# A change to a kernel

A Trainium2 kernel in raw Bass. Each change is traced through the code before it is run; then its result is given, and at the end why.

## The inputs

The reference program's inputs, by name, type and shape:

~~~text
L0_attn_x: float32 [2, 1024, 512]
L0_attn_Wq: float32 [512, 512]
L0_attn_bq: float32 [512]
L0_attn_Wk: float32 [512, 512]
L0_attn_bk: float32 [512]
L0_attn_Wv: float32 [512, 512]
L0_attn_bv: float32 [512]
L0_attn_Wo: float32 [512, 512]
L0_attn_bo: float32 [512]
L0_ffn_gate_w: float32 [1792, 512]
L0_ffn_gate_su: float32 [1792, 4]
L0_ffn_gate_sv: float32 [4, 512]
L0_ffn_up_w: float32 [1792, 512]
L0_ffn_up_su: float32 [1792, 4]
L0_ffn_up_sv: float32 [4, 512]
L0_ffn_down_w: float32 [512, 1792]
L0_ffn_down_su: float32 [512, 4]
L0_ffn_down_sv: float32 [4, 1792]
L1_attn_in_proj_w: float32 [10304, 512]
L1_attn_conv_weight: float32 [6144, 4]
L1_attn_conv_bias: float32 [6144]
L1_attn_dt_bias: float32 [64]
L1_attn_A_log: float32 [64]
L1_attn_D: float32 [64]
L1_attn_norm_weight: float32 [4096]
L1_attn_out_proj_w: float32 [512, 4096]
L1_ffn_w_gate_up: float32 [2752, 512]
L1_ffn_w_down: float32 [512, 1376]
~~~

## The kernel

This version passes the check below. Parts that the changes do not touch are left out, as marked.

~~~python
from contextlib import ExitStack
import concourse.bass as bass
from concourse import mybir
ALU = mybir.AluOpType
ACT = mybir.ActivationFunctionType
AX = mybir.AxisListType
F32 = mybir.dt.float32
F32R = mybir.dt.float32r
BF16 = mybir.dt.bfloat16
B, L, D = 2, 1024, 512
P = 128
TT = L // P
KT = D // P
HALF = 512
EPS = 1e-5
NEG = -1e30
AH, HD = 32, 16
QUAD = 4
NQ = AH // QUAD
VW = HD + 1
ROWS = 3 * HD
NF0 = 1792 // P
NF1 = (1376 + P - 1) // P
RANK = 4
MH, MP, MN, MG, MK = 64, 64, 128, 8, 4
HPG = MH // MG
GI = HPG * MP
XT = GI // P
CT = XT + 2
UNITS = 2 * MG
CPH = HALF // P
PROJ_AT = [(0, 1), (2,), (3, 4), (5,)]
SPLIT_AT = {1: (0, 1), 2: (2,), 3: (3, 4), 4: (5,)}
W_PER_G = CT + KT + XT
PROJ_PER_B = 2 * CT * MG
START = 1
ATT, PROJ, FFN0, STEPS_DT, MAMBA, FFN1, PHASES = range(7)
POST, PRE = range(2)
def build(nc, x, w_attn, qk_bias, bv, bo, w_ffn0, lr0, lr0_const, w_ffn1,
          w_mamba, w_dt, conv_par, dt_bias, a_log, d_skip, out):
    ctx = ExitStack()
    with ctx:
        def sb(name, shape, dt=F32, stack=ctx):
            return stack.enter_context(nc.sbuf_tensor(name, shape, dt))
        def sem(name):
            return ctx.enter_context(nc.semaphore(name))
        banks = ctx.enter_context(nc.psum_tensor("banks", [P, 8, HALF], F32))
        bank = [banks[:, i, :] for i in range(8)]
        X = sb("X", [P, TT, D])
        Y = sb("Y", [P, TT, D])
# ... lines 51 to 55 left out
        after = sb("after", [P, P])
# ... lines 57 to 64 left out
        shift = sb("shift", [P, 2, TT])
        with ExitStack() as s:
            xn = sb("xn", [P, 2, D], stack=s)
        with ExitStack() as s:
            V = sb("V", [P, TT, AH, VW], stack=s)
            with ExitStack() as s2:
                stack_q = [sb("stack_q0", [P, QUAD, L], F32R, stack=s2)]
                stack_k = [sb("stack_k0", [P, QUAD, L], F32R, stack=s2)]
# ... lines 73 to 84 left out
                rsum = sb("rsum", [P, CPH, QUAD], stack=s2)
                with ExitStack() as s3:
                    wv_raw = sb("wv_raw", [P, KT, D], stack=s3)
                    wv_hi = sb("wv_hi", [P, KT, D], F32R, stack=s3)
                    wv_lo = sb("wv_lo", [P, KT, D], F32R, stack=s3)
                    bv_sb = sb("bv_sb", [P, D], stack=s3)
                with ExitStack() as s3:
                    stack_q.append(sb("stack_q1", [P, QUAD, L], F32R, stack=s3))
                    stack_k.append(sb("stack_k1", [P, QUAD, L], F32R, stack=s3))
        with ExitStack() as s:
            sb("under_values", [P, TT, AH, VW], stack=s)
            wo_raw = sb("wo_raw", [P, KT, D], stack=s)
            wo_hi = sb("wo_hi", [P, KT, D], F32R, stack=s)
            wo_lo = sb("wo_lo", [P, KT, D], F32R, stack=s)
            bo_sb = sb("bo_sb", [P, D], stack=s)
        with ExitStack() as s:
            sb("under_xn_2", [P, 2, D], stack=s)
            f_raw = [sb(f"f_raw{i}", [P, 3, D], stack=s) for i in range(2)]
            f_hi = [sb(f"f_hi{i}", [P, 3, D], F32R, stack=s) for i in range(2)]
            f_lo = [sb(f"f_lo{i}", [P, 3, D], F32R, stack=s) for i in range(2)]
            f_lr = [sb(f"f_lr{i}", [RANK, 3 * P], stack=s) for i in range(2)]
            f_lrc = sb("f_lrc", [RANK, 3 * D], stack=s)
            sg = sb("sg", [P, 2, HALF], stack=s)
            hf = sb("hf", [P, 2, HALF], stack=s)
            h_hi = [sb(f"h_hi{i}", [P, L], F32R, stack=s) for i in range(2)]
            h_lo = [sb(f"h_lo{i}", [P, L], F32R, stack=s) for i in range(2)]
        with ExitStack() as s:
            EC, WE, ED, DTH, AHI, ALO = range(6)
            tab = sb("tab", [P, 6, TT, MH], stack=s)
            d_half = sb("d_half", [P, MH], stack=s)
            with ExitStack() as s2:
                m_raw = sb("m_raw", [P, 2, D], stack=s2)
                wx_hi = sb("wx_hi", [P, CT, D], F32R, stack=s2)
                wx_lo = sb("wx_lo", [P, CT, D], F32R, stack=s2)
                wg_hi = sb("wg_hi", [P, KT, D], F32R, stack=s2)
                wg_lo = sb("wg_lo", [P, KT, D], F32R, stack=s2)
                wy_hi = sb("wy_hi", [P, XT, D], F32R, stack=s2)
# ... lines 122 to 127 left out
                conv = [sb(f"conv{i}", [P, HALF], stack=s2) for i in range(2)]
                with ExitStack() as s3:
                    wdt_raw = sb("wdt_raw", [P, KT, MH], stack=s3)
                    wdt_hi = sb("wdt_hi", [P, KT, MH], F32R, stack=s3)
# ... lines 132 to 166 left out
        wv_in, wv_ready, v_used = sem("wv_in"), sem("wv_ready"), sem("v_used")
        wo_in, wo_ready, at_done, at_hi, at_free, o_done, o_free = (
            sem(n) for n in ("wo_in", "wo_ready", "at_done", "at_hi", "at_free", "o_done", "o_free"))
        wqk_in, wqk_ready, wqk_used = sem("wqk_in"), sem("wqk_ready"), sem("wqk_used")
        ring_done, ring_free = sem("ring_done"), sem("ring_free")
        part_hi_ready, part_lo_ready = sem("part_hi_ready"), sem("part_lo_ready")
        stacked = [sem("stacked0"), sem("stacked1")]
        ones_rows = sem("ones_rows")
        mx_ready, mask_built = sem("mx_ready"), sem("mask_built")
        mt_ready, mt_in = sem("mt_ready"), sem("mt_in")
        st_done = [sem("st_done0"), sem("st_done1")]
        exp_done = [sem("exp_done0"), sem("exp_done1")]
        masked = [sem("masked0"), sem("masked1")]
        pv_done, ot_ready, o_zero = sem("pv_done"), sem("ot_ready"), sem("o_zero")
        F = [{n: sem(f"{n}_{i}") for n in (
            "raw_in0", "raw_in1", "lr_const", "lr_done", "weff", "w_ready", "g_done", "u_done", "sg_done",
            "hf_done", "hi_done", "h_ready", "dn_done", "dn_used", "y_zero")}
            for i in range(2)]
        dt_turned_mm, dt_turned_ready = sem("dt_turned_mm"), sem("dt_turned_ready")
        dt_w_in, dt_w_ready, dt_mm, dt_sum, dt_soft, dt_a, dt_cs, dt_exp = (
            sem(n) for n in ("dt_w_in", "dt_w_ready", "dt_mm", "dt_sum", "dt_soft", "dt_a", "dt_cs", "dt_exp"))
        m_raw_in = [sem("m_raw_in0"), sem("m_raw_in1")]
        m_hi, m_split, cpar_in = sem("m_hi"), sem("m_split"), sem("cpar_in")
        gt_ready, m_zero = sem("gt_ready"), sem("m_zero")
        proj_done, gate_done = sem("proj_done"), sem("gate_done")
        pre_ready, conv_ready, cth_ready, xbc_ready = (
            sem(n) for n in ("pre_ready", "conv_ready", "cth_ready", "xbc_ready"))
        gate_th, gate_used = sem("gate_th"), sem("gate_used")
        xtr_done, x_tm_ready = sem("xtr_done"), sem("x_tm_ready")
        bc_done, bc_ready = sem("bc_done"), sem("bc_ready")
        au_ready, d_done, decay_ready, m_ready = (sem(n) for n in ("au_ready", "d_done", "decay_ready", "m_ready"))
# ... lines 198 to 208 left out
        def held(eng, semaphore, value):
            eng.wait_ge(semaphore, value)
            eng.sem_inc(held_waits, 1)
        def leave(eng, b, phase):
            eng.drain().then_inc(phase_end, 1)
        def enter(eng, b, phase):
            held(eng, phase_end, START + b * (5 * PHASES) + 5 * phase)
        STEPS = [(s, j) for s in range(2) for j in range(CPH * (s + 1))]
        PIECES = [(h, i, s, min((i + 1) * P - s * HALF, HALF), s == i // CPH)
                  for h in range(QUAD) for i in range(TT) for s in range(i // CPH + 1)]
        NS, NP = len(STEPS), len(PIECES)
        RING = 4 * (NQ // 2) + TT + NQ * (NP + 3)
        RING_BANKS = (4, 5, 7)
        STACKED = 16 * 6 * QUAD
        AHEAD = 6
# ... lines 224 to 258 left out
        ORDER = list(attention_order())
        def m_uses(last):
            uses = []
            for c in range(TT):
                s = c // CPH
                if not (last and s == 1):
                    uses += [("proj", s * CT + ft) for ft in PROJ_AT[c % CPH]]
                uses.append(("gate", c))
            return uses
        @block.sync
        def _(sp):
            sp.wait_ge(consts_ready, 1)
            with sp.Fori(0, B) as b:
                for h in range(2):
                    own = slice(h * CPH, (h + 1) * CPH)
                    held(sp, out_done[h], START + b * 16)
                    sp.dma_start(X[:, own, :], x[b].rearrange("(t p) d -> p t d", p=P)[:, own, :]
                                 ).then_inc(x_in[h], 16)
                enter(sp, b, ATT)
                def load_qk(f):
                    if f > 0:
                        held(sp, wqk_ready, b * 8 + 2 * f)
                        held(sp, part_lo_ready, b * 16 + 4 * f)
                    sp.dma_start(wqk_raw[:], w_attn[KT + 2 * f:KT + 2 * f + 2].rearrange("n p c -> p n c")
                                 ).then_inc(wqk_in, 16)
                    sp.dma_start(qk_b[:], qk_bias[f]).then_inc(wqk_in, 16)
                def stack(t):
# ... lines 286 to 290 left out
                    for h in range(QUAD):
                        src = slice(HD * (QUAD * par + h), HD * (QUAD * par + h + 1))
                        for dst, which, parts in ((stack_q[f % 2], 0, (part_hi, part_hi, part_lo)),
                                                  (stack_k[f % 2], 1, (part_hi, part_lo, part_hi))):
# ... lines 295 to 298 left out
                def put_maxima(t):
                    held(sp, mt_ready, b * NQ + t + 1)
                    for r, part in ((0, mt_hi), (1, mt_lo)):
                        at = 64 * (t % 2) + ROWS + r
                        sp.dma_start(stack_q[t // 2 % 2][at:at + 1, :, :].bitcast(F32),
                                     part[:].bitcast(F32)).then_inc(mt_in, 16)
                def ones_in(buf):
                    for row in (ROWS, ROWS + 1, 64 + ROWS, 64 + ROWS + 1):
                        sp.dma_start(stack_k[buf][row:row + 1, :, :].bitcast(F32), ones[0:QUAD * TT, :]
                                     ).then_inc(ones_rows, 16)
# ... lines 309 to 332 left out
                held(sp, pv_done, b * (NQ * NS) + (NQ - 2) * NS)
                sp.dma_start(wo_raw[:], w_attn[3 * KT:4 * KT].rearrange("n p c -> p n c")).then_inc(wo_in, 16)
                sp.dma_start(bo_sb[:], bo).then_inc(wo_in, 16)
                leave(sp, b, ATT)
                enter(sp, b, PROJ)
                leave(sp, b, PROJ)
                enter(sp, b, FFN0)
                def ffn_loads(i, w, n, lowrank):
                    f = F[i]
                    def load(p, par, first):
                        t = p * 2 + par
                        if not first:
                            held(sp, f["w_ready"], (b * n + t) * 3 - 3)
                        sp.dma_start(f_raw[par][:], w[t].rearrange("m p c -> p m c")).then_inc(f[f"raw_in{par}"], 16)
                        if lowrank:
                            sp.dma_start(f_lr[par][:], lr0[t]).then_inc(f[f"raw_in{par}"], 16)
                    load(0, 0, True)
                    load(0, 1, True)
                    with sp.Fori(1, n // 2) as p:
                        for par in range(2):
                            load(p, par, False)
                    if n % 2:
                        load(n // 2, 0, False)
                sp.dma_start(f_lrc[:], lr0_const).then_inc(F[0]["lr_const"], 16)
                ffn_loads(0, w_ffn0, NF0, True)
                leave(sp, b, FFN0)
                enter(sp, b, STEPS_DT)
                for dst, src in ((wdt_raw[:], w_dt), (dtb[:], dt_bias), (alog[:], a_log), (dsk[:], d_skip)):
                    sp.dma_start(dst, src).then_inc(dt_w_in, 16)
                leave(sp, b, STEPS_DT)
                def m_load(g, at, use, first=False):
                    if not first:
                        held(sp, m_split, b * (MG * W_PER_G) + use - 1)
                    sp.dma_start(m_raw[:, at % 2, :], w_mamba[g, at]).then_inc(m_raw_in[at % 2], 16)
                sp.dma_start(cpar[:], conv_par[0]).then_inc(cpar_in, 16)
                for n in range(CT):
                    m_load(0, n, n, n < 2)
                def m_group(g, last):
                    for n in range(CT, W_PER_G):
                        m_load(g, n, g * W_PER_G + n)
                    if not last:
                        for n in range(CT - 1):
                            m_load(g + 1, n, g * W_PER_G + (W_PER_G + n))
                        held(sp, conv_ready, b * PROJ_PER_B + g * (2 * CT) + 2 * CT)
                        held(sp, m_split, b * (MG * W_PER_G) + g * W_PER_G + W_PER_G)
                        sp.dma_start(cpar[:], conv_par[g + 1]).then_inc(cpar_in, 16)
                        m_load(g + 1, CT - 1, g * W_PER_G + (W_PER_G + CT - 1))
                with sp.Fori(0, MG - 1) as g:
                    m_group(g, False)
                m_group(MG - 1, True)
# ... lines 383 to 386 left out
                for h in range(2):
                    own = slice(h * CPH, (h + 1) * CPH)
                    held(sp, x_added, (b * 4 + 3) * TT + (h + 1) * CPH)
                    sp.dma_start(out[b].rearrange("(t p) d -> p t d", p=P)[:, own, :], X[:, own, :]
# ... lines 391 to 394 left out
        def _(pe):
            pe.wait_ge(consts_ready, 1)
            def three(dst, a_hi, a_lo, w_hi, w_lo, kt, first, last):
                pe.matmul(dst, a_hi(kt), w_hi(kt), start=first, stop=False)
                pe.matmul(dst, a_lo(kt), w_hi(kt), start=False, stop=False)
                return pe.matmul(dst, a_hi(kt), w_lo(kt), start=False, stop=last)
            def tokens(dst, i, w_hi, w_lo, cols=None):
                tok = slice(i * P, (i + 1) * P)
                for kt in range(KT):
                    r = three(dst, lambda k: xhi[:, k, tok], lambda k: xlo[:, k, tok],
                              lambda k: w_hi[:, k, :], lambda k: w_lo[:, k, :], kt, kt == 0, kt == KT - 1)
                return r
            def features(dst, w_hi, w_lo, s):
                tok = slice(s * HALF, (s + 1) * HALF)
                for kt in range(KT):
                    r = three(dst, lambda k: w_hi[:, k * P:(k + 1) * P], lambda k: w_lo[:, k * P:(k + 1) * P],
                              lambda k: xhi[:, k, tok], lambda k: xlo[:, k, tok], kt, kt == 0, kt == KT - 1)
                return r
            def norm_turn(e):
                for i in range(TT):
                    pe.wait_ge(xn_ready, e * TT + i + 1)
                    if i >= 2:
                        pe.wait_ge(xt_free, e * TT + i - 1)
                    for k in range(KT):
                        r = pe.transpose(bank[i % 2][:, k * P:(k + 1) * P], xn[:, i % 2, k * P:(k + 1) * P],
                                         ident[:])
                    r.then_inc(xt_done, 1)
                pe.wait_ge(xt_free, e * TT + TT)
            def ffn(b, i, n, lowrank):
                f = F[i]
                def factor(p, par, m, first=False):
                    t = p * 2 + par
                    if m == 0:
                        pe.wait_ge(f[f"raw_in{par}"], (b * ((n + 1 - par) // 2) + p) * 32 + 32)
                    dst = bank[4 + (3 * par + m) % 2]
                    if not (first and m < 2):
                        pe.wait_ge(f["weff"], (b * n + t) * 3 + m - 1)
                    if m < 2:
                        for k in range(KT):
                            r = pe.matmul(dst[:, k * P:(k + 1) * P],
                                          f_lrc[:, m * D + k * P:m * D + (k + 1) * P],
                                          f_lr[par][:, m * P:(m + 1) * P], start=True, stop=True,
                                          skip_group_check=True)
                    else:
                        r = pe.matmul(dst[:], f_lr[par][:, 2 * P:3 * P], f_lrc[:, 2 * D:3 * D],
                                      start=True, stop=True)
                    r.then_inc(f["lr_done"], 1)
                def gate(t, par, s, first=False):
                    if s == 0:
                        pe.wait_ge(f["w_ready"], (b * n + t) * 3 + 1)
                    if not first:
                        pe.wait_ge(f["hf_done"], (b * n + t) * 2 + s - 1)
                    features(bank[2 * s][:], f_hi[par][:, 0, :], f_lo[par][:, 0, :], s).then_inc(f["g_done"], 1)
                def up(t, par, s):
                    if s == 0:
                        pe.wait_ge(f["w_ready"], (b * n + t) * 3 + 2)
                    features(bank[2 * s + 1][:], f_hi[par][:, 1, :], f_lo[par][:, 1, :], s).then_inc(f["u_done"], 1)
                def down(t, par, i, first=False):
                    if i == 0:
                        pe.wait_ge(f["w_ready"], (b * n + t) * 3 + 3)
                    if i % CPH == 0:
                        pe.wait_ge(f["h_ready"], (b * n + t) * 2 + (i // CPH + 1))
                    for i in (i, i + 1):
                        if not (first and i < 2):
                            pe.wait_ge(f["dn_used"], (b * n + t) * TT + i - 1)
                        tok = slice(i * P, (i + 1) * P)
                        three(bank[6 + i % 2][:], lambda k: h_hi[par][:, tok], lambda k: h_lo[par][:, tok],
                              lambda k: f_hi[par][:, 2, :], lambda k: f_lo[par][:, 2, :], 0, True, True
                              ).then_inc(f["dn_done"], 1)
                def step(p, par, more2, more1, first=False):
                    t = p * 2 + par
                    for q in range(4):
                        if more2 and lowrank and q < 3:
                            factor(p + 1, par, q)
                        if more1:
                            (gate if q % 2 == 0 else up)(t + 1, 1 - par, q // 2)
                        down(t, par, 2 * q, first)
                if lowrank:
                    pe.wait_ge(f["lr_const"], b * 16 + 16)
                    for par in range(2):
                        for m in range(3):
                            factor(0, par, m, par == 0)
                for s in range(2):
                    gate(0, 0, s, True)
                    up(0, 0, s)
                step(0, 0, True, True, True)
                step(0, 1, True, True)
                with pe.Fori(1, (n - 2) // 2) as p:
                    for par in range(2):
                        step(p, par, True, True)
                for t in range((n - 2) // 2 * 2, n):
                    step(t // 2, t % 2, t + 2 < n, t + 1 < n)
            with pe.Fori(0, B) as b:
                norm_turn(b * 4)
                enter(pe, b, ATT)
# ... lines 490 to 598 left out
                for s in range(2):
                    tok = slice(s * HALF, (s + 1) * HALF)
                    for kt in range(KT):
                        r = three(bank[5 + s][0:MH, :], lambda k: wdt_hi[:, k, :], lambda k: wdt_lo[:, k, :],
# ... lines 603 to 609 left out
                def decay_sums():
                    pe.wait_ge(dt_a, b + 1)
                    for k, m in enumerate((upto, after, ones)):
                        pe.matmul(bank[5 + k][:], m[:], a_all[:].rearrange("p c h -> p (c h)"), start=True, stop=True
                                  ).then_inc(dt_cs, 1)
                def project(g, s, ft):
                    pe.wait_ge(m_split, b * (MG * W_PER_G) + g * W_PER_G + (ft + 1))
                    features(bank[ft % 2][:], wx_hi[:, ft, :], wx_lo[:, ft, :], s).then_inc(proj_done, 1)
                def bank_read(g, at, uses):
                    if at < 2:
                        pe.wait_ge(conv_ready, b * PROJ_PER_B + CT + g * (2 * CT))
                        pe.wait_ge(gate_used, START + (b * MG + g) * TT)
                        return
                    kind, n = uses[at - 2]
                    if kind == "proj":
                        pe.wait_ge(conv_ready, b * PROJ_PER_B + CT + g * (2 * CT) + (n + 1))
                    else:
                        pe.wait_ge(gate_used, START + (b * MG + g) * TT + (n + 1))
                def turn_out(it):
                    pe.wait_ge(yn_ready, START + it + 1)
                    for k in range(XT):
                        r = pe.transpose(bank[2][:, k * P:(k + 1) * P], yn[:, k * P:(k + 1) * P], ident[:])
                    r.then_inc(yt_done, 1)
                def project_out(it):
                    pe.wait_ge(yt_ready, START + it + 1)
                    for k in range(XT):
                        r = three(bank[3][:], lambda q: yt_hi[:, q, :], lambda q: yt_lo[:, q, :],
                                  lambda q: wy_hi[:, q, :], lambda q: wy_lo[:, q, :], k, k == 0, k == XT - 1)
                    r.then_inc(mo_done, 1)
                def decays(it):
                    pe.wait_ge(au_ready, it + 1)
                    pe.wait_ge(decay_ready, START + it)
                    for q in range(2):
                        h4 = slice(q * HPG // 2, (q + 1) * HPG // 2)
                        dst = bank[4 + q][:].rearrange("p (h l) -> p h l", l=P)
                        pe.matmul(dst, after_r[:], au_hi[:, h4, :], start=True, stop=False)
                        r = pe.matmul(dst, after_r[:], au_lo[:, h4, :], start=False, stop=True)
                    r.then_inc(d_done, 1)
# ... lines 648 to 736 left out
        def _(act):
            act.wait_ge(consts_ready, 1)
            def turned(src):
                return src.rearrange("p (k t) -> p k t", t=P)
            def normed_y(e):
                for i in range(TT):
                    if i % CPH == 0:
                        act.wait_ge(rstd_ready[POST], e * 2 + i // CPH + 1)
                    act.activation(Y[:, i, :], Y[:, i, :], ACT.Identity, scale=rstd[:, POST, i:i + 1],
                                   bias=shift[:, POST, i:i + 1]).then_inc(y_normed, 1)
            def normed_x(e):
                for i in range(TT + 1):
                    if i < TT:
                        if i % CPH == 0:
                            act.wait_ge(rstd_ready[PRE], e * 2 + i // CPH + 1)
                        if i >= 2:
                            act.wait_ge(xt_done, e * TT + i - 1)
                        act.activation(xn[:, i % 2, :], X[:, i, :], ACT.Identity, scale=rstd[:, PRE, i:i + 1],
                                       bias=shift[:, PRE, i:i + 1]).then_inc(xn_ready, 1)
                    if i > 0:
                        act.wait_ge(xt_done, e * TT + i)
                        act.copy(xhi[:, :, (i - 1) * P:i * P], turned(bank[(i - 1) % 2])).then_inc(xt_hi, 1)
            def ffn(b, i, n):
                f = F[i]
                def hidden(p, par, first=False):
                    for s in range(2):
                        it = (b * n + p * 2 + par) * 2 + s
                        act.wait_ge(f["g_done"], it + 1)
                        act.activation(sg[:, s, :], bank[2 * s], ACT.Silu).then_inc(f["sg_done"], 1)
                        act.wait_ge(f["hf_done"], it + 1)
                        if not first:
                            act.wait_ge(f["dn_done"], (b * n + p * 2 + par) * TT - TT)
                        act.copy(h_hi[par][:, s * HALF:(s + 1) * HALF], hf[:, s, :]).then_inc(f["hi_done"], 1)
                hidden(0, 0, True)
                hidden(0, 1, True)
                with act.Fori(1, n // 2) as p:
                    for par in range(2):
                        hidden(p, par)
                if n % 2:
                    hidden(n // 2, 0)
            with act.Fori(0, B) as b:
# ... lines 778 to 819 left out
                def split_hi(dst, n, g):
                    act.wait_ge(m_raw_in[n % 2], (b * (MG * W_PER_G // 2) + g * (W_PER_G // 2) + n // 2) * 16 + 16)
                    raw = m_raw[:, n % 2, :]
                    if n >= CT + KT:
                        col = CT * (MK + 1) + (n - CT - KT)
                        act.activation(raw, raw, ACT.Copy, scale=cpar[:, col:col + 1])
                        act.drain()
                    act.copy(dst, raw).then_inc(m_hi, 1)
                held(act, cpar_in, (b * MG + 1) * 16)
                for n in range(2):
# ... lines 830 to 845 left out
                def before_conv(src, pi, n, s, first=False):
                    ft, par = n % CT, n % 2
                    act.wait_ge(proj_done, pi + 1)
                    if not first:
                        act.wait_ge(xbc_ready, pi - 1)
                    if not s:
                        act.copy(carry[:, ft, :], src[:, HALF - MK + 1:HALF])
                    o = ft * (MK + 1)
                    act.activation(conv[par][:], src, ACT.Identity, scale=cpar[:, o + MK - 1:o + MK],
                                   bias=cpar[:, o + MK:o + MK + 1]).then_inc(pre_ready, 1)
                def conv_tanh(pi, n, s):
                    act.wait_ge(conv_ready, pi + 1)
                    act.activation(xbc[s][:, n % CT, :], conv[n % 2][:], ACT.Tanh, scale=0.5).then_inc(cth_ready, 1)
                def turned_hi(it):
                    act.wait_ge(yt_done, it + 1)
                    act.wait_ge(mo_done, START + it)
                    act.copy(yt_hi[:], turned(bank[2])).then_inc(yt_hi_ready, 1)
                def decay_exp(it):
                    act.wait_ge(d_done, START + it + 1)
                    act.wait_ge(intra_done, START + it)
                    act.activation(decay[:].rearrange("p (a h) l -> p a (h l)", a=2), banks[:, 4:6, :], ACT.Exp
                                   ).then_inc(decay_ready, 1)
# ... lines 868 to 871 left out
                    def more_splits(c):
                        if c == 0:
                            for k in range(2, KT):
                                split_hi(wg_hi[:, k, :], CT + k, g)
                        if c == 1:
                            for k in range(2, XT):
                                split_hi(wy_hi[:, k, :], CT + KT + k, g)
# ... lines 879 to 955 left out
        def _(dve):
# ... lines 957 to 975 left out
            def norm_lo(e):
                for i in range(TT):
                    dve.wait_ge(xt_hi, e * TT + i + 1)
                    dve.tensor_tensor(xlo[:, :, i * P:(i + 1) * P], bank[i % 2].rearrange("p (k t) -> p k t", t=P),
                                      xhi[:, :, i * P:(i + 1) * P].bitcast(F32), ALU.subtract).then_inc(xt_free, 1)
            def ffn(b, i, n, lowrank):
                f = F[i]
                def scale(p, par, m):
                    it = (b * n + p * 2 + par) * 3 + m
                    dve.wait_ge(f["lr_done"], it + 1)
                    dve.tensor_tensor(f_raw[par][:, m, :], f_raw[par][:, m, :], bank[4 + (3 * par + m) % 2],
                                      ALU.mult).then_inc(f["weff"], 1)
                def hidden(t, par, s):
                    it = (b * n + t) * 2 + s
                    dve.drain()
                    dve.wait_ge(f["sg_done"], it + 1)
                    dve.wait_ge(f["u_done"], it + 1)
                    dve.tensor_tensor(hf[:, s, :], sg[:, s, :], bank[2 * s + 1], ALU.mult).then_inc(f["hf_done"], 1)
                def hidden_lo(t, par, s):
                    dve.wait_ge(f["hi_done"], (b * n + t) * 2 + s + 1)
                    cols = slice(s * HALF, (s + 1) * HALF)
                    dve.tensor_tensor(h_lo[par][:, cols], hf[:, s, :], h_hi[par][:, cols].bitcast(F32),
                                      ALU.subtract).then_inc(f["h_ready"], 1)
                def gather(t, i):
                    for i in (i, i + 1):
                        dve.wait_ge(f["dn_done"], (b * n + t) * TT + (i + 1))
                        dve.tensor_tensor(Y[:, i, :], bank[6 + i % 2], Y[:, i, :], ALU.add).then_inc(f["dn_used"], 1)
                def step(p, par, more2, more1):
                    t = p * 2 + par
                    for q in range(4):
                        if more2 and lowrank and q < 3:
                            scale(p + 1, par, q)
                        if more1 and q % 2:
                            hidden(t + 1, 1 - par, q // 2)
                        gather(t, 2 * q)
                        if more1 and q % 2:
                            hidden_lo(t + 1, 1 - par, q // 2)
                if lowrank:
                    for par in range(2):
                        for m in range(3):
                            scale(0, par, m)
                for s in range(2):
                    hidden(0, 0, s)
                    dve.drain()
                    hidden_lo(0, 0, s)
                held(dve, f["y_zero"], b + 1)
                with dve.Fori(0, (n - 2) // 2) as p:
                    for par in range(2):
                        step(p, par, True, True)
                for t in range((n - 2) // 2 * 2, n):
                    step(t // 2, t % 2, t + 2 < n, t + 1 < n)
            with dve.Fori(0, B) as b:
# ... lines 1028 to 1034 left out
                for what, *arg in ORDER:
                    if what == "proj":
# ... lines 1037 to 1039 left out
                        dve.scalar_tensor_tensor(out=part_lo[:, which, cols], in0=bank[RING_BANKS[ring % 3]],
                                                 scalar=qk_b[:, which:which + 1],
                                                 in1=part_hi[:, which, cols].bitcast(F32),
                                                 op0=ALU.add, op1=ALU.subtract).then_inc(part_lo_ready, 1)
                        dve.drain().then_inc(ring_free, 1)
                        ring += 1
# ... lines 1046 to 1105 left out
                for i in range(TT + 1):
                    if i < TT:
                        dve.wait_ge(at_hi, b * TT + i + 1)
                        tok = slice(i * P, (i + 1) * P)
                        dve.tensor_tensor(xlo[:, :, tok], bank[2 + i % 2].rearrange("p (k t) -> p k t", t=P),
                                          xhi[:, :, tok].bitcast(F32), ALU.subtract).then_inc(at_free, 1)
                    if i > 0:
                        dve.wait_ge(o_done, b * TT + i)
# ... lines 1114 to 1125 left out
                def by_token(par_tile):
                    return par_tile[:].unsqueeze(1).broadcast_to([P, TT, MH])
# ... lines 1128 to 1140 left out
                dve.drain()
                dve.tensor_tensor(a_all[:], dt_sp[:], by_token(neg_a), ALU.mult).then_inc(dt_a, 1)
                dve.tensor_scalar(tab[:, DTH, :, :], dt_sp[:], 0.5, None, ALU.mult)
                dve.drain()
# ... lines 1145 to 1168 left out
                def twice_silu(pi, n, s):
                    dve.wait_ge(cth_ready, pi + 1)
                    dve.scalar_tensor_tensor(out=xbc[s][:, n % CT, :], in0=xbc[s][:, n % CT, :], scalar=1.0,
                                             in1=conv[n % 2][:], op0=ALU.add, op1=ALU.mult).then_inc(xbc_ready, 1)
                def masked(it):
                    cb = bank[3][:, P:2 * P]
                    dve.wait_ge(bc_ready, START + it + 1)
                    dve.tensor_tensor(cb, cb, quarter[:], ALU.mult)
                    dve.drain()
                    dve.wait_ge(decay_ready, START + it + 1)
                    dve.tensor_tensor(decay[:], decay[:], cb.unsqueeze(1).broadcast_to([P, HPG, P]), ALU.mult
                                      ).then_inc(m_ready, 1)
                def turned_lo(it):
                    dve.wait_ge(yt_hi_ready, it + 1)
                    dve.tensor_tensor(yt_lo[:], bank[2].rearrange("p (k t) -> p k t", t=P), yt_hi[:].bitcast(F32),
                                      ALU.subtract).then_inc(yt_ready, 1)
                def gather(it, c):
                    dve.wait_ge(mo_done, START + it + 1)
                    dve.tensor_tensor(Y[:, c, :], bank[3], Y[:, c, :], ALU.add).then_inc(mo_used, 1)
                def by_head(t):
                    return t.rearrange("p (h d) -> p h d", d=MP)
                def tables(g, s):
                    heads = bass.ds(g * HPG, HPG)
                    for kind in range(6):
                        dve.tensor_copy(gt[:, kind, s * CPH:(s + 1) * CPH, :],
                                        tab[:, kind, s * CPH:(s + 1) * CPH, heads])
                    dve.tensor_copy(gd[:, s, :], d_half[:, heads]).then_inc(gt_ready, 1)
                def m_group(g, first, last):
# ... lines 1197 to 1202 left out
                    for c in range(TT):
# ... lines 1204 to 1225 left out
                        dve.scalar_tensor_tensor(out=g_th[:], in0=g_th[:], scalar=1.0, in1=bank[at % 2],
                                                 op0=ALU.add, op1=ALU.mult).then_inc(gate_used, 1)
                        at += 1
                        dve.wait_ge(inter_used, START + it + 1)
# ... lines 1230 to 1245 left out
                        dve.scalar_tensor_tensor(out=yn[:], in0=yv[:], scalar=rg[:], in1=g_th[:],
                                                 op0=ALU.mult, op1=ALU.mult).then_inc(yn_ready, 1)
                tables(0, 0)
                for n in range(CT):
# ... lines 1250 to 1256 left out
                m_group(0, True, False)
                with dve.Fori(1, MG - 1) as g:
                    m_group(g, False, False)
                m_group(MG - 1, False, True)
# ... lines 1261 to 1271 left out
        def _(pool):
# ... lines 1273 to 1277 left out
            def select(m, src, op, p_step, x_step, fill):
                pool.affine_select(out=m[:], in_=src[:], compare_op=op, fill=fill, base=0,
                                   pattern=[[x_step, P]], channel_multiplier=p_step)
# ... lines 1281 to 1288 left out
            pool.drain().then_inc(consts_ready, 1)
            def split(hi, lo, raw):
                pool.tensor_scalar(hi, raw, 1.0, 1.0, ALU.mult, ALU.mult)
                pool.drain()
                return pool.tensor_tensor(lo, raw, hi.bitcast(F32), ALU.subtract)
            def root(kind, e, h):
                own = slice(h * CPH, (h + 1) * CPH)
                pool.wait_ge(var_ready[kind], e * 2 + h + 1)
                pool.tensor_tensor(rstd[:, kind, own], var_eps[:, kind, own], half_neg[:, 0:CPH], ALU.pow)
                pool.drain()
                pool.tensor_tensor(shift[:, kind, own], neg_mean[:, kind, own], rstd[:, kind, own], ALU.mult
                                   ).then_inc(rstd_ready[kind], 1)
            def add_normed(e, e_next):
                root(POST, e, 0)
                root(POST, e, 1)
                for i in range(TT):
                    pool.wait_ge(y_normed, e * TT + i + 1)
                    pool.tensor_tensor(X[:, i, :], X[:, i, :], Y[:, i, :], ALU.add).then_inc(x_added, 1)
                    if e_next is not None and i == CPH + 1:
                        root(PRE, e_next, 0)
                if e_next is not None:
                    root(PRE, e_next, 1)
                pool.drain()
            def ffn(b, i, n, lowrank):
                f = F[i]
                pool.memset(Y[:], 0.0).then_inc(f["y_zero"], 1)
                def split_tile(p, par, first=False):
                    t = b * n + p * 2 + par
                    for m in range(3):
                        if lowrank:
                            held(pool, f["weff"], t * 3 + (m + 1))
                        elif m == 0:
                            held(pool, f[f"raw_in{par}"], (b * ((n + 1 - par) // 2) + p) * 16 + 16)
                        if not first:
                            if m == 0:
                                held(pool, f["u_done"], t * 2 - 2)
                            if m == 2:
                                held(pool, f["dn_done"], t * TT - TT)
                        split(f_hi[par][:, m, :], f_lo[par][:, m, :], f_raw[par][:, m, :]).then_inc(f["w_ready"], 1)
                split_tile(0, 0, True)
                split_tile(0, 1, True)
                with pool.Fori(1, n // 2) as p:
                    for par in range(2):
                        split_tile(p, par)
                if n % 2:
                    split_tile(n // 2, 0)
            with pool.Fori(0, B) as b:
                root(PRE, b * 4, 0)
                root(PRE, b * 4, 1)
                enter(pool, b, ATT)
                pool.memset(mask_qk[:], 0.0)
                pool.drain()
                pool.affine_select(out=mask_qk[:, HALF - P:HALF], in_=mask_qk[:, HALF - P:HALF],
                                   compare_op=ALU.is_ge, fill=NEG, base=0, pattern=[[-1, P]],
                                   channel_multiplier=1).then_inc(mask_built, 1)
                ring = 0
                for what, *arg in ORDER:
                    if what == "proj":
                        f, use = arg
                        ring += 1
# ... lines 1349 to 1389 left out
                def split_lo(hi, lo, n, g):
                    pool.wait_ge(m_hi, b * (MG * W_PER_G) + g * W_PER_G + (n + 1))
                    pool.tensor_tensor(lo, m_raw[:, n % 2, :], hi.bitcast(F32), ALU.subtract).then_inc(m_split, 1)
                def decay_terms(c, it):
                    held(pool, d_done, START + it)
                    for dst, kind in ((au_hi, AHI), (au_lo, ALO)):
                        r = pool.affine_select(out=dst[:], in_=gt[:, kind, c, :].unsqueeze(2).broadcast_to([P, HPG, P]),
                                               compare_op=ALU.is_ge, fill=0.0, base=0, pattern=[[0, HPG], [1, P]],
                                               channel_multiplier=-1)
                    r.then_inc(au_ready, 1)
                def by_head(t):
                    return t.rearrange("p (h d) -> p h d", d=MP)
                def per_head(t):
                    return t.unsqueeze(2).broadcast_to([P, HPG, MP])
                def m_group(g, first, last):
                    sm = (b * MG + g) * (TT - 1)
                    for c in range(TT):
                        it = (b * MG + g) * TT + c
                        pool.wait_ge(x_tm_ready, START + it + 1)
                        pool.wait_ge(intra_done, START + it)
                        pool.tensor_tensor(by_head(xdt[:]), by_head(x_tm[:]), per_head(gt[:, DTH, c, :]), ALU.mult)
                        if c < TT - 1:
                            pool.wait_ge(st_mm, START + sm + c)
                            pool.tensor_tensor(by_head(xw[:]), by_head(x_tm[:]), per_head(gt[:, WE, c, :]), ALU.mult)
                        pool.wait_ge(y_ready, START + it)
                        pool.tensor_tensor(by_head(xd[:]), by_head(x_tm[:]), per_head(gd[:, c // CPH, :]), ALU.mult
                                           ).then_inc(pool_x, 1)
                        if c == 1:
# ... lines 1418 to 1422 left out
                        if c < TT - 1:
                            pool.wait_ge(state_ready, it + 1)
                            pool.wait_ge(inter_done, START + it + 1)
                            pool.tensor_tensor(by_head(state[:]), by_head(state[:]), per_head(gt[:, ED, c, :]),
                                               ALU.mult).then_inc(state_dec, 1)
                            if c == CPH - 1:
                                held(pool, gt_ready, (b * MG + g) * 2 + 2)
# ... lines 1430 to 1433 left out
                        held(pool, ss_ready, START + it + 1)
                        pool.tensor_scalar(rg[:], ss[:], 4.0 / GI, 4 * EPS, ALU.mult, ALU.add)
                        pool.drain()
                        pool.tensor_tensor(rg[:], rg[:], half_neg[:, 0:1], ALU.pow).then_inc(rg_ready, 1)
# ... lines 1438 to 1453 left out
                m_group(0, True, False)
                with pool.Fori(1, MG - 1) as g:
                    m_group(g, False, False)
                m_group(MG - 1, False, True)
# ... lines 1458 to 1463 left out
def kernel(**inputs):
    import numpy as np
    import concourse.bacc as bacc
    from concourse.bass_utils import run_bass_kernel_spmd as run
    a = {k: np.asarray(v) for k, v in inputs.items()}
    def by_out(w):
        n = w.shape[0] // P
        return w.reshape(n, P, KT, P).transpose(0, 3, 2, 1).reshape(n, P, KT * P)
    def by_in(w):
        return w.T.reshape(-1, P, w.shape[0])
    def rows(w, n):
        return np.pad(w, ((0, n - w.shape[0]), (0, 0)))
    def everywhere(v):
        return np.broadcast_to(v[None, :], (P, v.shape[0]))
# ... lines 1478 to 1497 left out
    def channels(v):
        rest = v.shape[1:]
        return np.concatenate([v[:inner].reshape(MG, XT, P, *rest), v[inner:inner + gn].reshape(MG, 1, P, *rest),
                               v[inner + gn:].reshape(MG, 1, P, *rest)], 1)
# ... lines 1502 to 1515 left out
    for name, v in arrays.items():
        v = np.ascontiguousarray(v)
        feed[f"in_{name}"] = v
        args[name] = nc.dram_tensor(f"in_{name}", v.shape, mybir.dt.from_np(v.dtype), kind="ExternalInput").ap()
    args["out"] = nc.dram_tensor("out_y", (B, L, D), F32, kind="ExternalOutput").ap()
# ... lines 1521 to 1524 left out
~~~

## The check

Each version is built for the chip and then run in the instruction-level simulator with its race detector on. The run must end, and the outputs must be finite and agree with the reference within bounds. A version can fail by a data race, a semaphore race, a deadlock, NaN or inf, wrong values, a read of memory that it has not written, or a refusal by the build. The simulator fills memory that was never written with NaN and refuses most reads of bytes that still belong to an earlier tile.

## Change 1, to the kernel above

~~~diff
--- before.py
+++ after.py
@@ -22,6 +22,8 @@
 NF0 = 1792 // P
 NF1 = (1376 + P - 1) // P
 RANK = 4
+STACK_AT = (0, 32, 64)
+STACK = STACK_AT[-1] + RANK
 MH, MP, MN, MG, MK = 64, 64, 128, 8, 4
 HPG = MH // MG
 GI = HPG * MP
@@ -102,8 +104,10 @@
             f_raw = [sb(f"f_raw{i}", [P, 3, D], stack=s) for i in range(2)]
             f_hi = [sb(f"f_hi{i}", [P, 3, D], F32R, stack=s) for i in range(2)]
             f_lo = [sb(f"f_lo{i}", [P, 3, D], F32R, stack=s) for i in range(2)]
-            f_lr = [sb(f"f_lr{i}", [RANK, 3 * P], stack=s) for i in range(2)]
-            f_lrc = sb("f_lrc", [RANK, 3 * D], stack=s)
+            lr_raw = [sb(f"lr_raw{i}", [STACK, 3 * P], stack=s) for i in range(2)]
+            lrc_raw = sb("lrc_raw", [STACK, 3 * D], stack=s)
+            f_lr = [sb(f"f_lr{i}", [STACK, 3 * P], F32R, stack=s) for i in range(2)]
+            f_lrc = sb("f_lrc", [STACK, 3 * D], F32R, stack=s)
             sg = sb("sg", [P, 2, HALF], stack=s)
             hf = sb("hf", [P, 2, HALF], stack=s)
             h_hi = [sb(f"h_hi{i}", [P, L], F32R, stack=s) for i in range(2)]
@@ -179,7 +183,7 @@
         masked = [sem("masked0"), sem("masked1")]
         pv_done, ot_ready, o_zero = sem("pv_done"), sem("ot_ready"), sem("o_zero")
         F = [{n: sem(f"{n}_{i}") for n in (
-            "raw_in0", "raw_in1", "lr_const", "lr_done", "weff", "w_ready", "g_done", "u_done", "sg_done",
+            "raw_in0", "raw_in1", "lr_const", "lr_zero", "lr_ready", "lr_done", "weff", "w_ready", "g_done", "u_done", "sg_done",
             "hf_done", "hi_done", "h_ready", "dn_done", "dn_used", "y_zero")}
             for i in range(2)]
         dt_turned_mm, dt_turned_ready = sem("dt_turned_mm"), sem("dt_turned_ready")
@@ -345,7 +349,8 @@
                             held(sp, f["w_ready"], (b * n + t) * 3 - 3)
                         sp.dma_start(f_raw[par][:], w[t].rearrange("m p c -> p m c")).then_inc(f[f"raw_in{par}"], 16)
                         if lowrank:
-                            sp.dma_start(f_lr[par][:], lr0[t]).then_inc(f[f"raw_in{par}"], 16)
+                            for at in STACK_AT:
+                                sp.dma_start(lr_raw[par][at:at + RANK, :], lr0[t]).then_inc(f[f"raw_in{par}"], 16)
                     load(0, 0, True)
                     load(0, 1, True)
                     with sp.Fori(1, n // 2) as p:
@@ -353,7 +358,9 @@
                             load(p, par, False)
                     if n % 2:
                         load(n // 2, 0, False)
-                sp.dma_start(f_lrc[:], lr0_const).then_inc(F[0]["lr_const"], 16)
+                held(sp, F[0]["lr_zero"], b + 1)
+                for at in STACK_AT:
+                    sp.dma_start(lrc_raw[at:at + RANK, :], lr0_const).then_inc(F[0]["lr_const"], 16)
                 ffn_loads(0, w_ffn0, NF0, True)
                 leave(sp, b, FFN0)
                 enter(sp, b, STEPS_DT)
@@ -425,7 +432,7 @@
                 def factor(p, par, m, first=False):
                     t = p * 2 + par
                     if m == 0:
-                        pe.wait_ge(f[f"raw_in{par}"], (b * ((n + 1 - par) // 2) + p) * 32 + 32)
+                        pe.wait_ge(f["lr_ready"], b * n + t + 1)
                     dst = bank[4 + (3 * par + m) % 2]
                     if not (first and m < 2):
                         pe.wait_ge(f["weff"], (b * n + t) * 3 + m - 1)
@@ -470,7 +477,6 @@
                             (gate if q % 2 == 0 else up)(t + 1, 1 - par, q // 2)
                         down(t, par, 2 * q, first)
                 if lowrank:
-                    pe.wait_ge(f["lr_const"], b * 16 + 16)
                     for par in range(2):
                         for m in range(3):
                             factor(0, par, m, par == 0)
@@ -1311,7 +1317,18 @@
                 pool.drain()
             def ffn(b, i, n, lowrank):
                 f = F[i]
+                if lowrank:
+                    for raw in (lrc_raw, *lr_raw):
+                        pool.memset(raw[:], 0.0)
+                    pool.drain().then_inc(f["lr_zero"], 1)
                 pool.memset(Y[:], 0.0).then_inc(f["y_zero"], 1)
+                def factor_tile(p, par):
+                    held(pool, f[f"raw_in{par}"], (b * ((n + 1 - par) // 2) + p) * 64 + 64)
+                    pool.tensor_scalar(f_lr[par][:], lr_raw[par][:], 1.0, 1.0, ALU.mult, ALU.mult)
+                    pool.drain()
+                    low = slice(STACK_AT[1], STACK_AT[1] + RANK)
+                    pool.tensor_tensor(f_lr[par][low, :], lr_raw[par][low, :], f_lr[par][low, :].bitcast(F32),
+                                       ALU.subtract).then_inc(f["lr_ready"], 1)
                 def split_tile(p, par, first=False):
                     t = b * n + p * 2 + par
                     for m in range(3):
@@ -1325,11 +1342,26 @@
                             if m == 2:
                                 held(pool, f["dn_done"], t * TT - TT)
                         split(f_hi[par][:, m, :], f_lo[par][:, m, :], f_raw[par][:, m, :]).then_inc(f["w_ready"], 1)
-                split_tile(0, 0, True)
-                split_tile(0, 1, True)
-                with pool.Fori(1, n // 2) as p:
+                if lowrank:
+                    held(pool, f["lr_const"], b * 48 + 48)
+                    pool.tensor_scalar(f_lrc[:], lrc_raw[:], 1.0, 1.0, ALU.mult, ALU.mult)
+                    pool.drain()
+                    low = slice(STACK_AT[2], STACK_AT[2] + RANK)
+                    pool.tensor_tensor(f_lrc[low, :], lrc_raw[low, :], f_lrc[low, :].bitcast(F32), ALU.subtract)
+                    pool.drain()
+                    for par in range(2):
+                        factor_tile(0, par)
+                for par in range(2):
+                    split_tile(0, par, True)
+                    if lowrank:
+                        factor_tile(1, par)
+                with pool.Fori(1, n // 2 - 1) as p:
                     for par in range(2):
                         split_tile(p, par)
+                        if lowrank:
+                            factor_tile(p + 1, par)
+                for par in range(2):
+                    split_tile(n // 2 - 1, par)
                 if n % 2:
                     split_tile(n // 2, 0)
             with pool.Fori(0, B) as b:
~~~

### Trace

1. The diff, hunk by hunk.
- Constants: `STACK_AT = (0, 32, 64)`, `STACK = 68`.
- SBUF: new F32 `lr_raw[0..1]` [68, 384] and `lrc_raw` [68, 1536]; `f_lr`, `f_lrc` grow from 4 to 68 partitions and become F32R.
- Semaphores: `lr_zero`, `lr_ready` in both `F` sets.
- SP `load`: three DMAs of `lr0[t]` into `lr_raw[par]`, each +16 on `raw_in{par}`.
- SP: waits on `lr_zero`, then three DMAs into `lrc_raw` on `lr_const`.
- PE `factor`: waits on `lr_ready` in place of `raw_in{par}`.
- PE: the `lr_const` wait is removed.
- Pool `ffn`: memsets and `lr_zero`; `factor_tile`.
- Pool: builds `f_lrc`; the `split_tile` loop is re-cut for both calls of `ffn`.

2. Arithmetic. `f_lr` holds hi at rows 0-3, lo at 32-35, hi at 64-67. `f_lrc` holds hi, hi, lo. Contracting over 68 rows gives hi·hi + lo·hi + hi·lo. The other rows are zero from the memsets, copied by `tensor_scalar` over the whole tile, so every byte of `f_lr` and `f_lrc` is written under its own name before PE reads it.

3. Operands. Both matmul operands are now F32R, start at partition 0, K = 68, outputs of 128 or 512 columns in banks 4 and 5. The Pool subtracts start at partitions 32 and 64, with all three operands on the same partitions and a `drain` after the producing copy. DMAs write only F32 tiles, so no cast is asked of the SP queue. Whether K = 68 in float32r is refused, the Trainium skill does not say; this stays open.

4. Space. Growth per partition is 2·1536 + 6144 = 9216 bytes. The FFN scope: 4096 + 3·12288 + 9216 + 9216 + 4096 + 4096 + 8192 + 8192 = 83968 bytes. The attention scope's printed tiles already take V 8·32·17·4 = 17408 plus four stacks of 16384, 82944 bytes, with more tiles in left-out lines. The FFN scope is about 1 KiB above that lower bound; a full total cannot be formed. Semaphores grow by four; the full count is also partly left out.

5. Start of phase. The memsets overlay memory of earlier phases; Pool's `enter` before `ffn` lies in left-out lines. `held(sp, lr_zero, b + 1)` stands before the `lrc_raw` DMAs and before `ffn_loads`, so all first DMAs follow the drained memsets. `lr_const` gains 48 per batch and Pool waits `b * 48 + 48`. PE's lost wait is covered: `lr_ready` ≥ 1 comes from `factor_tile(0, 0)`, which follows the `pool.drain()` after the `f_lrc` subtract.

6. Counts, n = NF0 = 14, b = 0. Each load adds 4·16 = 64 to `raw_in{par}`, seven loads per parity, 448 per batch, matching `(b*7 + p)*64 + 64`. `factor_tile` order: tiles 0, 1, then 2, 3, then `Fori(1, 6)` gives p+1 = 2..6, tiles 4..13. That is 14 increments in tile order, matching `b*n + t + 1`. `split_tile` covers p = 0, 1..5, 6. For n = NF1 = 11: p = 0, `Fori(1, 4)`, p = 4, then `split_tile(5, 0)`: 11 tiles, the old sequence.

7. Can a later load fill the `raw_in` count early? Load t+2 waits `w_ready ≥ 3(t+2) - 3 = 3t + 3`, the end of `split_tile(t)`, which Pool runs after `factor_tile(t)` passed its wait. One load per semaphore is in flight.

8. Does load t+2 overwrite `lr_raw[par]` under `factor_tile(t)`? The first read is drained. The subtract that reads rows 32-35 is followed by `split_tile(t)`, whose `split` has a `pool.drain()` before the `w_ready` increment. The DMA is ordered after it. For `f_raw`, the same wait follows `weff ≥ 3t+3` and the split reads.

9. Does `factor_tile(t+2)` overwrite `f_lr[par]` while PE reads tile t? It follows `split_tile(t)`, which held on `weff ≥ 3t+3`; DVE raises that only after `lr_done ≥ 3t+3`, attached to the last matmul of `factor(t, 2)`. Closed. DVE's `scale` on `f_raw` is ordered after the DMA through `lr_done` ← `lr_ready` ← `raw_in`.

10. The new dependency: in PE's `step(t)`, q = 0, `factor(p + 1, par, 0)` waits `lr_ready ≥ t+3`, which needs the whole of `split_tile(t)` and load t+2. Formerly the wait was on `raw_in` for load t+2, which also needed `w_ready ≥ 3t+3`. What is new is Pool blocking on load t+2 before `split_tile(t+1)`. Load t+2 needs only `split_tile(t)` and the earlier loads on SP, so Pool is released.

11. Cycle test, first trips. PE: factors of tiles 0 and 1 need `lr_ready` 1 and 2, both given before any split. `weff` reaches 6. `split_tile(0)` gives `w_ready` 3, load 2 issues, `factor_tile(1, 0)` gives `lr_ready` 3. PE's `gate(0)`/`up(0)` need `w_ready` 1, 2. `step(0)`: `factor(2, 0)` passes; `gate(1)` needs `w_ready ≥ 4`, from `split_tile(1)`, which needs `weff ≥ 4` only. Then load 3 and `lr_ready` 4.

12. Middle trip. `split_tile(2)` needs `weff` 7..9, `u_done ≥ 2`, `dn_done ≥ 8`: the factors of tile 2 and all downs of tile 0, all within `step(0)`. `step(1)` needs `lr_ready` 4, already given, then `gate(2)` needs `w_ready ≥ 7`. In general `step(t)` opens on `split_tile(t)`, which needs `step(t-2)` only: `dn_done ≥ 8t - 8`, `u_done ≥ 2t - 2`. No cycle forms. One case within a step: `gate(t+1)` at q = 0 needs `split_tile(t+1)` m = 0, whose `weff` came from `step(t-1)`.

13. Last trips. `factor_tile(6, 1)` waits `raw_in1 ≥ 448`, load 13, which waits `w_ready ≥ 36`, the end of `split_tile(11)`. PE's loop ends at p = 5 with factors of tiles 12 and 13; steps 12 and 13 have `more2` false. At b = 1 the first waits are `lr_ready ≥ 15`, `raw_in ≥ 512`, `lr_zero ≥ 2`, all reached.

14. Pool neighbours. In the prologue `factor_tile(0, 0)`'s subtract is followed by `factor_tile(0, 1)`, on other tiles. The `Y` memset follows the drain and touches none of the new tiles. The in-place subtract reads and writes identical elements.

15. Does the wait on `lr_zero` or `lr_ready` meet mixed increments? Each has one incrementing engine. `lr_ready` increments on Pool are separated by the drain inside each `factor_tile`. `lr_const` is waited at its full sum.

16. Weighing. No certain fault was found. The riskiest new access is Pool's rewrite of `f_lr[par]` against PE's matmuls of the tile two back, closed by `held(pool, f["weff"], t * 3 + (m + 1))`. Left open are a build refusal over space, semaphores, loop registers on Pool or the K = 68 float32r matmul, and the unseen phase entry. The forecast is a pass.

Verdict before the run: it passes the check (chance of passing: 77 in 100).

### Result

The version failed with a data race.

~~~text
RaceCondition: Serialization hazard (Pool instruction with Q7 core 0 reading SBUF partitions 32-47 then Pool instruction with Q7 core 2 reading SBUF partitions 32-47): the earlier instruction is Pool instruction #185 and engine Pool is only synchronized with Pool instructions through #184 when the current instruction issues; two Q7 cores both reading, or both writing, the same 16 SBUF partitions at the same time can corrupt data and hang the Pool engine (seen on trn2 hardware). Make the Pool engine wait for the earlier instruction's completion before it issues the current one.
Earlier instruction:
I-16827 :  PL TensorTensor out=[dt.float32r@f_lr0_set+12288:[[384, 4], [1, 384]]] in=[dt.float32@lr_raw0_set+12288:[[384, 4], [1, 384]], dt.float32@f_lr0_set+12288:[[384, 4], [1, 384]]] op=AluOpType.subtract  update:S[lr_ready_0]++1
Current instruction:
I-16830 :  PL TensorScalarPtr out=[dt.float32r@f_lr1_set:[[384, 68], [1, 384]]] in=[dt.float32@lr_raw1_set:[[384, 68], [1, 384]], 1, 1] op0=AluOpType.mult reverse0=False op1=AluOpType.mult reverse1=False apply_transpose=False is_tensor_scalar_addr=False is_scalar_tensor_tensor=False is_tensor_tensor_scan=False negate_second_output=False 
~~~

## Trying a fix

The message sets the low-part subtract of `factor_tile(0, 0)` on `lr_raw0`/`f_lr0` (Pool #185) against the copy into `f_lr1` of `factor_tile(0, 1)`; Pool is synchronized only through #184. Cores are counted from the operand's start partition: `low` begins at 32, so core 0 reads partitions 32-47's group, while the copy of 68 partitions from 0 gives that group to core 2. Step 14 cleared the pair for using other tiles, but the hazard concerns partitions. Change 1 brought the subtract in with no `drain` behind it. The same gap stands before each `split_tile` that follows a `factor_tile`, whose 128-partition copy also uses core 2 there. The repair must complete the subtract before the next Pool instruction; a `drain` closing `factor_tile` serves every call. The `f_lrc` subtract is already drained on both sides.

~~~diff
--- before.py
+++ after.py
@@ -1330,4 +1330,5 @@
                     pool.tensor_tensor(f_lr[par][low, :], lr_raw[par][low, :], f_lr[par][low, :].bitcast(F32),
                                        ALU.subtract).then_inc(f["lr_ready"], 1)
+                    pool.drain()
                 def split_tile(p, par, first=False):
                     t = b * n + p * 2 + par
~~~

Each subtract at partition 32 now has a drain on both sides, so no instruction starting at partition 0 meets it on other cores. The drain waits only for Pool's own work, so it adds no cycle, count or space. The build has already passed. Still unproven are later waits, the float32r values over 68 rows and hazards in left-out Pool lines that the first fault may have hidden; the printed counts agree, so a pass is likely. Chance of passing: 86 in 100.

The patched version passed the check.

The run confirms the cause: with `pool.drain()` after the subtract, the race is gone and no other fault shows in the simulator; the patched version was not run on a chip. The patch cures the fault and keeps the whole change. It gives up only the overlap of the subtract with the next Pool instruction. No other printed place needs mending; that each later call needs its drain was not tested alone.

## Why change 1 failed

The deciding rule comes from the message: two Q7 cores must not both read, or both write, the same 16 partitions at once, whatever the tiles. The Trainium skill, "GPSIMD Engine Reference", says consecutive Pool instructions are no barrier between cores. Before the change, Pool's printed FFN instructions all started at partition 0, so each core kept to its own partitions. On a chip, whether the two cores meet depends on timing.

The trace in hindsight. Step 14 stood on the exact pair: "`factor_tile(0, 0)`'s subtract is followed by `factor_tile(0, 1)`, on other tiles." It assumed that Pool instructions on different bytes need no ordering, and it did not ask which cores serve the shared partitions.

Step 3 noted the starts at partitions 32 and 64 but looked only at the `drain` before each subtract, not after it.

The printed code showed an asymmetry. The `f_lrc` subtract on `low` is followed by `pool.drain()`. The subtract in `factor_tile` carries only `then_inc(f["lr_ready"], 1)`, and Pool never waits on `lr_ready` directly. The skill's warning on consecutive Pool instructions was not consulted.

Step 16's "No certain fault was found" follows from step 14. Step 16 also named Pool's rewrite of `f_lr[par]` as the riskiest new access; that one was closed, and the failing pair was not weighed. The counts in steps 4, 6, 12 and 13 recount correctly, and the patched version passed with them unchanged.

To carry over. When two Pool instructions both read, or both write, the same group of 16 partitions and their start partitions give that group to different cores, check that a drain or a wait on the earlier one's completion stands between them. Look on both sides of the added instruction, even when the tiles differ.
